# Software-pipelining the split products of layers 1 and 2 across VectorE and TensorE, with chunk 0's layer 0 moved to VectorE

A Trainium2 kernel in raw Bass, reviewed for correctness before it was run.

## The reference

~~~python
import numpy as np
import jax
import jax.numpy as jnp
def _softmax(x, axis=-1):
    return jax.nn.softmax(x, axis=axis)
def _gelu(x):
    return jax.nn.gelu(x, approximate=True)
def _silu(x):
    return jax.nn.silu(x)
def _sigmoid(x):
    return jax.nn.sigmoid(x)
def _layernorm(x, axis=-1, eps=1e-05):
    m = jnp.mean(x, axis=axis, keepdims=True)
    v = jnp.var(x, axis=axis, keepdims=True)
    return (x - m) / jnp.sqrt(v + eps)
def _scatter_add(tgt, idx, src, axis=0):
    return tgt.at[idx].add(src)
def _segment_sum(src, seg, n):
    return jax.ops.segment_sum(src, seg, n)
kernel_name = 'mk_dlrm_tower_d1_rec_r8_fc60b7'
def setup_inputs(seed: int=0):
    np.random.seed(seed)
    _w = jnp.asarray
    def _rec_inputs():
        import jax
        import jax.numpy as jnp
        _tk = jax.random.key(seed)
        dense_ctx = jax.random.normal(jax.random.fold_in(_tk, 190), (512, 16), jnp.float32)
        ids = jnp.stack([jax.random.randint(jax.random.fold_in(_tk, 200 + f), (512,), 0, v, jnp.int32) for f, v in enumerate([1250, 1000, 1250, 125000, 1250, 1000, 12500, 1000, 12500, 1000, 1250, 1250, 1000, 1000, 125000, 1250, 1250, 1000, 1250, 1250, 1000, 1250, 12500, 125000, 125000, 1250, 1000, 1000, 125000, 125000, 1000, 12500, 125000, 12500, 1250, 1000, 12500, 125000, 12500])], axis=1)
        tbl_0 = 0.05 * jax.random.normal(jax.random.fold_in(_tk, 500 + 0), (1250, 16), jnp.float32)
        tbl_1 = 0.05 * jax.random.normal(jax.random.fold_in(_tk, 500 + 1), (1000, 16), jnp.float32)
        tbl_2 = 0.05 * jax.random.normal(jax.random.fold_in(_tk, 500 + 2), (1250, 16), jnp.float32)
        tbl_3 = 0.05 * jax.random.normal(jax.random.fold_in(_tk, 500 + 3), (125000, 16), jnp.float32)
        tbl_4 = 0.05 * jax.random.normal(jax.random.fold_in(_tk, 500 + 4), (1250, 16), jnp.float32)
        tbl_5 = 0.05 * jax.random.normal(jax.random.fold_in(_tk, 500 + 5), (1000, 16), jnp.float32)
        tbl_6 = 0.05 * jax.random.normal(jax.random.fold_in(_tk, 500 + 6), (12500, 16), jnp.float32)
        tbl_7 = 0.05 * jax.random.normal(jax.random.fold_in(_tk, 500 + 7), (1000, 16), jnp.float32)
        tbl_8 = 0.05 * jax.random.normal(jax.random.fold_in(_tk, 500 + 8), (12500, 16), jnp.float32)
        tbl_9 = 0.05 * jax.random.normal(jax.random.fold_in(_tk, 500 + 9), (1000, 16), jnp.float32)
        tbl_10 = 0.05 * jax.random.normal(jax.random.fold_in(_tk, 500 + 10), (1250, 16), jnp.float32)
        tbl_11 = 0.05 * jax.random.normal(jax.random.fold_in(_tk, 500 + 11), (1250, 16), jnp.float32)
        tbl_12 = 0.05 * jax.random.normal(jax.random.fold_in(_tk, 500 + 12), (1000, 16), jnp.float32)
        tbl_13 = 0.05 * jax.random.normal(jax.random.fold_in(_tk, 500 + 13), (1000, 16), jnp.float32)
        tbl_14 = 0.05 * jax.random.normal(jax.random.fold_in(_tk, 500 + 14), (125000, 16), jnp.float32)
        tbl_15 = 0.05 * jax.random.normal(jax.random.fold_in(_tk, 500 + 15), (1250, 16), jnp.float32)
        tbl_16 = 0.05 * jax.random.normal(jax.random.fold_in(_tk, 500 + 16), (1250, 16), jnp.float32)
        tbl_17 = 0.05 * jax.random.normal(jax.random.fold_in(_tk, 500 + 17), (1000, 16), jnp.float32)
        tbl_18 = 0.05 * jax.random.normal(jax.random.fold_in(_tk, 500 + 18), (1250, 16), jnp.float32)
        tbl_19 = 0.05 * jax.random.normal(jax.random.fold_in(_tk, 500 + 19), (1250, 16), jnp.float32)
        tbl_20 = 0.05 * jax.random.normal(jax.random.fold_in(_tk, 500 + 20), (1000, 16), jnp.float32)
        tbl_21 = 0.05 * jax.random.normal(jax.random.fold_in(_tk, 500 + 21), (1250, 16), jnp.float32)
        tbl_22 = 0.05 * jax.random.normal(jax.random.fold_in(_tk, 500 + 22), (12500, 16), jnp.float32)
        tbl_23 = 0.05 * jax.random.normal(jax.random.fold_in(_tk, 500 + 23), (125000, 16), jnp.float32)
        tbl_24 = 0.05 * jax.random.normal(jax.random.fold_in(_tk, 500 + 24), (125000, 16), jnp.float32)
        tbl_25 = 0.05 * jax.random.normal(jax.random.fold_in(_tk, 500 + 25), (1250, 16), jnp.float32)
        tbl_26 = 0.05 * jax.random.normal(jax.random.fold_in(_tk, 500 + 26), (1000, 16), jnp.float32)
        tbl_27 = 0.05 * jax.random.normal(jax.random.fold_in(_tk, 500 + 27), (1000, 16), jnp.float32)
        tbl_28 = 0.05 * jax.random.normal(jax.random.fold_in(_tk, 500 + 28), (125000, 16), jnp.float32)
        tbl_29 = 0.05 * jax.random.normal(jax.random.fold_in(_tk, 500 + 29), (125000, 16), jnp.float32)
        tbl_30 = 0.05 * jax.random.normal(jax.random.fold_in(_tk, 500 + 30), (1000, 16), jnp.float32)
        tbl_31 = 0.05 * jax.random.normal(jax.random.fold_in(_tk, 500 + 31), (12500, 16), jnp.float32)
        tbl_32 = 0.05 * jax.random.normal(jax.random.fold_in(_tk, 500 + 32), (125000, 16), jnp.float32)
        tbl_33 = 0.05 * jax.random.normal(jax.random.fold_in(_tk, 500 + 33), (12500, 16), jnp.float32)
        tbl_34 = 0.05 * jax.random.normal(jax.random.fold_in(_tk, 500 + 34), (1250, 16), jnp.float32)
        tbl_35 = 0.05 * jax.random.normal(jax.random.fold_in(_tk, 500 + 35), (1000, 16), jnp.float32)
        tbl_36 = 0.05 * jax.random.normal(jax.random.fold_in(_tk, 500 + 36), (12500, 16), jnp.float32)
        tbl_37 = 0.05 * jax.random.normal(jax.random.fold_in(_tk, 500 + 37), (125000, 16), jnp.float32)
        tbl_38 = 0.05 * jax.random.normal(jax.random.fold_in(_tk, 500 + 38), (12500, 16), jnp.float32)
        _rk = jax.random.fold_in(_tk, 7)
        W_top1 = 0.0606339 * jax.random.normal(jax.random.fold_in(_tk, 801), (272, 512), jnp.float32)
        W_top2 = 0.0441942 * jax.random.normal(jax.random.fold_in(_tk, 802), (512, 256), jnp.float32)
        W_top3 = 0.0625 * jax.random.normal(jax.random.fold_in(_tk, 803), (256, 1), jnp.float32)
        b_top1 = jnp.zeros((512,), jnp.float32)
        b_top2 = jnp.zeros((256,), jnp.float32)
        return (dense_ctx, ids, tbl_0, tbl_1, tbl_2, tbl_3, tbl_4, tbl_5, tbl_6, tbl_7, tbl_8, tbl_9, tbl_10, tbl_11, tbl_12, tbl_13, tbl_14, tbl_15, tbl_16, tbl_17, tbl_18, tbl_19, tbl_20, tbl_21, tbl_22, tbl_23, tbl_24, tbl_25, tbl_26, tbl_27, tbl_28, tbl_29, tbl_30, tbl_31, tbl_32, tbl_33, tbl_34, tbl_35, tbl_36, tbl_37, tbl_38, W_top1, b_top1, W_top2, b_top2, W_top3)
    dense_ctx, ids, tbl_0, tbl_1, tbl_2, tbl_3, tbl_4, tbl_5, tbl_6, tbl_7, tbl_8, tbl_9, tbl_10, tbl_11, tbl_12, tbl_13, tbl_14, tbl_15, tbl_16, tbl_17, tbl_18, tbl_19, tbl_20, tbl_21, tbl_22, tbl_23, tbl_24, tbl_25, tbl_26, tbl_27, tbl_28, tbl_29, tbl_30, tbl_31, tbl_32, tbl_33, tbl_34, tbl_35, tbl_36, tbl_37, tbl_38, W_top1, b_top1, W_top2, b_top2, W_top3 = _rec_inputs()
    def _L0_rec_setup():
        import jax, jax.numpy as jnp
        import numpy as np
        B, F, D = (1024, 39, 16)
        HIDDEN = [128, 128, 128]
        def _cin(x, Ws, bs):
            F0 = x.shape[1]
            h = x
            outs = []
            n = len(Ws)
            for i, (W, b) in enumerate(zip(Ws, bs)):
                L = W.shape[-1]
                Fk = h.shape[1]
                Wr = W.reshape(F0, Fk, L)
                z = jnp.einsum('bfd,bgd->bfgd', x, h)
                cur = jax.nn.relu(jnp.einsum('bfgd,fgl->bld', z, Wr) + b[None, :, None])
                if i != n - 1:
                    h = cur[:, :L // 2]
                    direct = cur[:, L // 2:]
                else:
                    direct = cur
                outs.append(direct)
            return jnp.concatenate(outs, axis=1).sum(-1)
        key = jax.random.key(seed)
        ks = jax.random.split(key, 8)
        x = jax.random.normal(ks[0], (B, F, D), dtype=jnp.float32)
        field_nums = [F]
        Ws, bs = ([], [])
        for i, L in enumerate(HIDDEN):
            fan_in = field_nums[0] * field_nums[-1]
            lim = np.sqrt(6.0 / fan_in)
            Ws.append(jax.random.uniform(ks[1 + i], (fan_in, L), jnp.float32, -lim, lim))
            bs.append(jnp.zeros((L,), jnp.float32))
            field_nums.append(L // 2)
        return {'x': x, 'W0': Ws[0], 'W1': Ws[1], 'W2': Ws[2], 'b0': bs[0], 'b1': bs[1], 'b2': bs[2]}
    _L0_rec_all = _L0_rec_setup()
    _L0_rec_in = {k: v for k, v in _L0_rec_all.items() if k in ('W0', 'W1', 'W2', 'b0', 'b1', 'b2')}
    del _L0_rec_all
    return {'dense_ctx': dense_ctx, 'ids': ids, 'tbl_0': tbl_0, 'tbl_1': tbl_1, 'tbl_2': tbl_2, 'tbl_3': tbl_3, 'tbl_4': tbl_4, 'tbl_5': tbl_5, 'tbl_6': tbl_6, 'tbl_7': tbl_7, 'tbl_8': tbl_8, 'tbl_9': tbl_9, 'tbl_10': tbl_10, 'tbl_11': tbl_11, 'tbl_12': tbl_12, 'tbl_13': tbl_13, 'tbl_14': tbl_14, 'tbl_15': tbl_15, 'tbl_16': tbl_16, 'tbl_17': tbl_17, 'tbl_18': tbl_18, 'tbl_19': tbl_19, 'tbl_20': tbl_20, 'tbl_21': tbl_21, 'tbl_22': tbl_22, 'tbl_23': tbl_23, 'tbl_24': tbl_24, 'tbl_25': tbl_25, 'tbl_26': tbl_26, 'tbl_27': tbl_27, 'tbl_28': tbl_28, 'tbl_29': tbl_29, 'tbl_30': tbl_30, 'tbl_31': tbl_31, 'tbl_32': tbl_32, 'tbl_33': tbl_33, 'tbl_34': tbl_34, 'tbl_35': tbl_35, 'tbl_36': tbl_36, 'tbl_37': tbl_37, 'tbl_38': tbl_38, 'W_top1': W_top1, 'b_top1': b_top1, 'W_top2': W_top2, 'b_top2': b_top2, 'W_top3': W_top3, 'L0_rec_W0': _L0_rec_in['W0'], 'L0_rec_W1': _L0_rec_in['W1'], 'L0_rec_W2': _L0_rec_in['W2'], 'L0_rec_b0': _L0_rec_in['b0'], 'L0_rec_b1': _L0_rec_in['b1'], 'L0_rec_b2': _L0_rec_in['b2']}
def reference(dense_ctx, ids, tbl_0, tbl_1, tbl_2, tbl_3, tbl_4, tbl_5, tbl_6, tbl_7, tbl_8, tbl_9, tbl_10, tbl_11, tbl_12, tbl_13, tbl_14, tbl_15, tbl_16, tbl_17, tbl_18, tbl_19, tbl_20, tbl_21, tbl_22, tbl_23, tbl_24, tbl_25, tbl_26, tbl_27, tbl_28, tbl_29, tbl_30, tbl_31, tbl_32, tbl_33, tbl_34, tbl_35, tbl_36, tbl_37, tbl_38, W_top1, b_top1, W_top2, b_top2, W_top3, L0_rec_W0, L0_rec_W1, L0_rec_W2, L0_rec_b0, L0_rec_b1, L0_rec_b2):
    import jax
    import jax.numpy as jnp
    def _L0_rec_ref(x, W0, W1, W2, b0, b1, b2):
        import jax, jax.numpy as jnp
        import numpy as np
        B, F, D = (1024, 39, 16)
        HIDDEN = [128, 128, 128]
        def _cin(x, Ws, bs):
            F0 = x.shape[1]
            h = x
            outs = []
            n = len(Ws)
            for i, (W, b) in enumerate(zip(Ws, bs)):
                L = W.shape[-1]
                Fk = h.shape[1]
                Wr = W.reshape(F0, Fk, L)
                z = jnp.einsum('bfd,bgd->bfgd', x, h)
                cur = jax.nn.relu(jnp.einsum('bfgd,fgl->bld', z, Wr) + b[None, :, None])
                if i != n - 1:
                    h = cur[:, :L // 2]
                    direct = cur[:, L // 2:]
                else:
                    direct = cur
                outs.append(direct)
            return jnp.concatenate(outs, axis=1).sum(-1)
        return _cin(x, [W0, W1, W2], [b0, b1, b2])
    e = jnp.stack([tbl_0[ids[:, 0]], tbl_1[ids[:, 1]], tbl_2[ids[:, 2]], tbl_3[ids[:, 3]], tbl_4[ids[:, 4]], tbl_5[ids[:, 5]], tbl_6[ids[:, 6]], tbl_7[ids[:, 7]], tbl_8[ids[:, 8]], tbl_9[ids[:, 9]], tbl_10[ids[:, 10]], tbl_11[ids[:, 11]], tbl_12[ids[:, 12]], tbl_13[ids[:, 13]], tbl_14[ids[:, 14]], tbl_15[ids[:, 15]], tbl_16[ids[:, 16]], tbl_17[ids[:, 17]], tbl_18[ids[:, 18]], tbl_19[ids[:, 19]], tbl_20[ids[:, 20]], tbl_21[ids[:, 21]], tbl_22[ids[:, 22]], tbl_23[ids[:, 23]], tbl_24[ids[:, 24]], tbl_25[ids[:, 25]], tbl_26[ids[:, 26]], tbl_27[ids[:, 27]], tbl_28[ids[:, 28]], tbl_29[ids[:, 29]], tbl_30[ids[:, 30]], tbl_31[ids[:, 31]], tbl_32[ids[:, 32]], tbl_33[ids[:, 33]], tbl_34[ids[:, 34]], tbl_35[ids[:, 35]], tbl_36[ids[:, 36]], tbl_37[ids[:, 37]], tbl_38[ids[:, 38]]], axis=1)
    z = _L0_rec_ref(e, L0_rec_W0, L0_rec_W1, L0_rec_W2, L0_rec_b0, L0_rec_b1, L0_rec_b2)
    z = z.reshape(z.shape[0], -1)
    h = jnp.concatenate([z, dense_ctx], axis=1)
    h = jnp.maximum(h @ W_top1 + b_top1, 0.0)
    h = jnp.maximum(h @ W_top2 + b_top2, 0.0)
    y = h @ W_top3
    return y
_drawn_inputs = setup_inputs
def setup_inputs(seed=0):
    import zlib
    import numpy as np
    out = dict(_drawn_inputs(seed))
    spreads = {'b_top1': (0.0, 2.0),
     'b_top2': (0.0, 2.0),
     'L0_rec_b0': (0.0, 0.331),
     'L0_rec_b1': (0.0, 0.487),
     'L0_rec_b2': (0.0, 0.8)}
    factors = {'tbl_0': 8.0,
     'tbl_1': 8.0,
     'tbl_2': 8.0,
     'tbl_3': 8.0,
     'tbl_4': 8.0,
     'tbl_5': 8.0,
     'tbl_6': 8.0,
     'tbl_7': 8.0,
     'tbl_8': 8.0,
     'tbl_9': 8.0,
     'tbl_10': 8.0,
     'tbl_11': 8.0,
     'tbl_12': 8.0,
     'tbl_13': 8.0,
     'tbl_14': 8.0,
     'tbl_15': 8.0,
     'tbl_16': 8.0,
     'tbl_17': 8.0,
     'tbl_18': 8.0,
     'tbl_19': 8.0,
     'tbl_20': 8.0,
     'tbl_21': 8.0,
     'tbl_22': 8.0,
     'tbl_23': 8.0,
     'tbl_24': 8.0,
     'tbl_25': 8.0,
     'tbl_26': 8.0,
     'tbl_27': 8.0,
     'tbl_28': 8.0,
     'tbl_29': 8.0,
     'tbl_30': 8.0,
     'tbl_31': 8.0,
     'tbl_32': 8.0,
     'tbl_33': 8.0,
     'tbl_34': 8.0,
     'tbl_35': 8.0,
     'tbl_36': 8.0,
     'tbl_37': 8.0,
     'tbl_38': 8.0,
     'L0_rec_W0': 8.0,
     'L0_rec_W1': 5.653,
     'L0_rec_W2': 4.807,
     'dense_ctx': 8.0}
    for name, (base, spread) in spreads.items():
        noise = np.random.default_rng([zlib.crc32(name.encode()), seed]).standard_normal(out[name].shape)
        drawn = base * np.exp(spread * noise) if base else spread * noise
        out[name] = jnp.asarray(drawn.astype(out[name].dtype))
    for name, factor in factors.items():
        out[name] = (out[name] * factor).astype(out[name].dtype)
    return out
~~~

## The kernel before

This version passed the check below.

~~~python
from contextlib import ExitStack
from itertools import cycle
import concourse.bass as bass
import concourse.mybir as mybir
F32 = mybir.dt.float32
F32R = mybir.dt.float32r
I32 = mybir.dt.int32
ALU = mybir.AluOpType
ACT = mybir.ActivationFunctionType
AX_X = mybir.AxisListType.X
P = 128
F = 39
D = 16
B = 512
CB = 32
CN = CB * D
CHUNKS = B // CB
PAIRS = CHUNKS // 2
HALF = 64
L = 128
OFFS = 20
J0 = 3
R0 = J0 * F
T0 = -(-OFFS // J0)
R0_LAST = (OFFS - J0 * (T0 - 1)) * F
T1 = -(-F // 2)
G = 4
H = 2
NG1 = -(-T1 // G)
K0 = -(-T0 // H)
XROWS = 60
NG = 10
GF = P // CB
DOUBLE = 2
C_RING = 4
HL_RING = 2
HL0_RING = K0
TOP = 512
TOP2 = 256
DENSE = 16
def build(nc, table, ids, bases, w0a, w0b, w1s, w1f, w2s, w2f, biases, denseT, wt1, bt1, wt2, bt2, wt3, out):
    ctx = ExitStack()
    with ctx:
        def sb(name, shape, dt=F32):
            return ctx.enter_context(nc.sbuf_tensor(name, shape, dt))
        def bank(name):
            return ctx.enter_context(nc.psum_tensor(name, [P, CN], F32))
        def sem(name):
            return ctx.enter_context(nc.semaphore(name))
        xT = [nc.dram_tensor(f"xT{q}", [XROWS, CN], F32, kind="Internal") for q in range(2)]
        ids_sb = sb("ids_sb", [P, CHUNKS * NG], I32)
        bases_sb = sb("bases_sb", [P, NG], I32)
        rows_sb = sb("rows_sb", [P, 2, NG], I32)
        emb = sb("emb", [P, 2, NG, D])
        xa = sb("xa", [R0, CN])
        xb = sb("xb", [R0, T0, CN])
        xrep = sb("xrep", [P, NG1 + DOUBLE, G, CN])
        zf = sb("zf", [P, C_RING, H, CN])
        hl = sb("hl", [P, HL_RING, 2, H, CN], F32R)
        z0 = sb("z0", [R0, 2, H, CN])
        hl0 = sb("hl0", [R0, HL0_RING, 2, H, CN], F32R)
        w0_sb = sb("w0_sb", [R0, 2, T0, L], F32R)
        w1_sb = sb("w1_sb", [P, 2, NG1, H, L], F32R)
        w2_sb = sb("w2_sb", [P, 2, NG1, H, L], F32R)
        w1f_sb = sb("w1f_sb", [P, NG1, H, L])
        w2f_sb = sb("w2f_sb", [P, NG1, H, L])
        bias_sb = sb("bias_sb", [P, 3])
        direct01 = sb("direct01", [P, 2, CN])
        direct2 = sb("direct2", [P, CN])
        sums01 = sb("sums01", [P, B])
        sums2 = sb("sums2", [P, B])
        dense_sb = sb("dense_sb", [DENSE, B])
        wt1_sb = sb("wt1_sb", [P, 2, TOP])
        wt1d_sb = sb("wt1d_sb", [DENSE, TOP])
        wt2_sb = sb("wt2_sb", [P, TOP // P, TOP2])
        wt3_sb = sb("wt3_sb", [P, TOP2 // P])
        bt1_sb = sb("bt1_sb", [P, TOP // P])
        bt2_sb = sb("bt2_sb", [P, TOP2 // P])
        w0_in0 = z0[:, 0].rearrange("p h n -> p (h n)")[:, 0:T0 * L]
        w0_in1 = z0[:, 1].rearrange("p h n -> p (h n)")[:, 0:T0 * L]
        zf_flat = zf[:].rearrange("p r h n -> p (r h n)")
        NW = NG1 * H * L
        w1_in_sb = zf_flat[:, 0:NW]
        w2_in_sb = zf_flat[:, NW:2 * NW]
        top1 = zf_flat[:, 0:TOP // P * B].rearrange("p (m b) -> p m b", b=B)
        top2 = zf_flat[:, TOP // P * B:(TOP + TOP2) // P * B].rearrange("p (m b) -> p m b", b=B)
        y_sb = zf_flat[0:1, (TOP + TOP2) // P * B:((TOP + TOP2) // P + 1) * B]
        acc = [bank("acc0"), bank("acc1")]
        h1 = bank("h1")
        h2 = bank("h2")
        zs = ctx.enter_context(nc.psum_tensor("zs", [P, 2, H, CN], F32))
        ids_in = sem("ids_in")
        small_in = sem("small_in")
        w0_in = sem("w0_in")
        w12_in = sem("w12_in")
        top_in = sem("top_in")
        w_step = sem("w_step")
        rows_ready = sem("rows_ready")
        gathers_begun = sem("gathers_begun")
        copies_begun = sem("copies_begun")
        gathered = [sem(f"gathered{q}") for q in range(2)]
        xT_written = [sem(f"xT_written{q}") for q in range(2)]
        x0_loaded = sem("x0_loaded")
        xrep_loaded = [sem(f"xrep_loaded{g}") for g in range(NG1 + DOUBLE)]
        zf_made = sem("zf_made")
        zf_free = sem("zf_free")
        zs_made = sem("zs_made")
        hi_made = sem("hi_made")
        lo_made = sem("lo_made")
        hl_free = sem("hl_free")
        z0_made = sem("z0_made")
        hi0_made = sem("hi0_made")
        lo0_made = sem("lo0_made")
        hl0_free = sem("hl0_free")
        h1_ready = sem("h1_ready")
        h2_ready = sem("h2_ready")
        direct01_ready = sem("direct01_ready")
        direct2_ready = sem("direct2_ready")
        sums01_done = sem("sums01_done")
        sums2_done = sem("sums2_done")
        top_done = sem("top_done")
        top_relu = sem("top_relu")
        y_done = sem("y_done")
        y_out = sem("y_out")
        block = ctx.enter_context(nc.Block())
        def group(layer, c, g):
            return c * (2 * NG1) + ((layer - 1) * NG1 + g)
        def over_pairs(eng, pair):
            pair(0, True, False)
            with eng.Fori(1, PAIRS - 1) as i:
                pair(i, False, False)
            pair(PAIRS - 1, False, True)
        def known(c, *values):
            return isinstance(c, int) and c in values
        def xrep_slot(q, g):
            return q * DOUBLE + g if g < DOUBLE else g + DOUBLE
        def tiles0(k):
            return min(H, T0 - H * k)
        @block.sync
        def _(sp):
            sp.dma_start(ids_sb[:], ids).then_inc(ids_in, 16)
            sp.dma_start(bases_sb[:], bases).then_inc(ids_in, 16)
            sp.dma_start(bias_sb[:], biases).then_inc(small_in, 16)
            sp.dma_start(w0_in0, w0a.rearrange("p t l -> p (t l)")).then_inc(w0_in, 16)
            sp.dma_start(w0_in1, w0b.rearrange("p t l -> p (t l)")).then_inc(w0_in, 16)
            sp.dma_start(w1_in_sb, w1s).then_inc(w12_in, 16)
            sp.dma_start(w2_in_sb, w2s).then_inc(w12_in, 16)
            def transpose_x(i, q):
                sp.wait_ge(gathered[q], (i + 1) * (NG * 16))
                sp.sem_inc(copies_begun, 1)
                if not known(i, 0):
                    sp.wait_ge(x0_loaded, (i * 2 + q - 1) * (2 * J0 * 16))
                    sp.sem_inc(copies_begun, 1)
                    for g in range(NG1):
                        sp.wait_ge(xrep_loaded[xrep_slot(q, g)], (i if g < DOUBLE else i * 2 + q - 1) * 32)
                        sp.sem_inc(copies_begun, 1)
                for row0, rows in ((0, F), (F, XROWS - F)):
                    for a in range(GF):
                        n = (rows - 1 - a) // GF + 1
                        dst = bass.AP(tensor=xT[q], offset=(row0 + a) * CN,
                                      ap=[[D, CB], [GF * CN, n], [1, D]])
                        sp.dma_start(dst, emb[a * CB:(a + 1) * CB, q, 0:n, :]).then_inc(xT_written[q], 16)
                sp.wait_ge(xT_written[q], (i + 1) * (2 * GF * 16))
                sp.sem_inc(copies_begun, 1)
            def load_x0(i, q):
                c = i * 2 + q
                if not known(c, 0):
                    sp.wait_ge(z0_made, c * K0)
                for j in range(J0):
                    rows = slice(j * F, (j + 1) * F)
                    sp.dma_start(xa[rows, :], xT[q].ap()[0:F, :]).then_inc(x0_loaded, 16)
                    window = bass.AP(tensor=xT[q], offset=j * CN, ap=[[CN, F], [J0 * CN, T0], [1, CN]])
                    sp.dma_start(xb[rows, :, :], window).then_inc(x0_loaded, 16)
            def load_xrep(i, q, groups):
                c = i * 2 + q
                for g in groups:
                    back = 2 if g < DOUBLE else 1
                    if not (isinstance(c, int) and c < back):
                        sp.wait_ge(zf_made, group(2, c - back, g + 1))
                    for a in range(2):
                        src = bass.AP(tensor=xT[q], offset=(2 * G * g + a) * CN,
                                      ap=[[0, HALF], [2 * CN, G], [1, CN]])
                        slot = xrep_slot(q, g)
                        sp.dma_start(xrep[a * HALF:(a + 1) * HALF, slot, :, :], src).then_inc(xrep_loaded[slot], 16)
            early, late = range(DOUBLE), range(DOUBLE, NG1)
            transpose_x(0, 0)
            load_x0(0, 0)
            load_xrep(0, 0, range(NG1))
            sp.dma_start(w1f_sb[:].rearrange("p g h l -> p (g h l)"), w1f).then_inc(w12_in, 16)
            sp.dma_start(w2f_sb[:].rearrange("p g h l -> p (g h l)"), w2f).then_inc(w12_in, 16)
            transpose_x(0, 1)
            load_x0(0, 1)
            sp.dma_start(dense_sb[:], denseT).then_inc(top_in, 16)
            sp.dma_start(wt1_sb[0:HALF, 0, :], wt1[HALF:P, :]).then_inc(top_in, 16)
            sp.dma_start(wt1_sb[HALF:P, 0, :], wt1[0:HALF, :]).then_inc(top_in, 16)
            sp.dma_start(wt1_sb[:, 1, :], wt1[P:2 * P, :]).then_inc(top_in, 16)
            sp.dma_start(wt1d_sb[:], wt1[2 * P:, :]).then_inc(top_in, 16)
            sp.dma_start(wt2_sb[:], wt2.rearrange("(k p) n -> p k n", p=P)).then_inc(top_in, 16)
            sp.dma_start(wt3_sb[:], wt3).then_inc(top_in, 16)
            sp.dma_start(bt1_sb[:], bt1).then_inc(top_in, 16)
            sp.dma_start(bt2_sb[:], bt2).then_inc(top_in, 16)
            def pair(i, first, last):
                for q in range(2):
                    if last and q == 1:
                        break
                    i1, q1 = (i, 1) if q == 0 else (i + 1, 0)
                    load_xrep(i1, q1, early)
                    if not last:
                        transpose_x(i + 1, q)
                        load_x0(i + 1, q)
                    load_xrep(i1, q1, late)
            over_pairs(sp, pair)
            sp.wait_ge(y_done, 1)
            sp.dma_start(out.rearrange("b o -> o b"), y_sb).then_inc(y_out, 16)
            sp.wait_ge(y_out, 16)
        @block.gpsimd
        def _(pool):
            def gather(i, q):
                if not known(i, 0):
                    pool.wait_ge(xT_written[q], i * (2 * GF * 16))
                pool.tensor_tensor(rows_sb[:, q, :], ids_sb[:, bass.ds((i * 2 + q) * NG, NG)],
                                   bases_sb[:], ALU.add).then_inc(rows_ready, 1)
                pool.wait_ge(rows_ready, i * 2 + (q + 1))
                pool.sem_inc(gathers_begun, 1)
                for g in range(NG):
                    n = min(P, (F - GF * g) * CB)
                    pool.indirect_dma_start(
                        out=emb[0:n, q, g, :], out_offset=None, in_=table,
                        in_offset=bass.IndirectOffsetOnAxis(ap=rows_sb[0:n, q, g:g + 1], axis=0),
                    ).then_inc(gathered[q], 16)
            def layer0(i, q):
                c = i * 2 + q
                def product(k):
                    n, at = tiles0(k), c * K0 + k
                    if not (isinstance(at, int) and at < 2):
                        pool.wait_ge(lo0_made, at - 1)
                    pool.tensor_tensor(z0[:, k % 2, 0:n, :], xb[:, H * k:H * k + n, :],
                                       xa[:].unsqueeze(1).to_broadcast([R0, n, CN]),
                                       ALU.mult).then_inc(z0_made, 1)
                def rest(k):
                    n = tiles0(k)
                    pool.wait_ge(hi0_made, c * K0 + (k + 1))
                    pool.tensor_tensor(hl0[:, k, 1, 0:n, :], z0[:, k % 2, 0:n, :],
                                       hl0[:, k, 0, 0:n, :].bitcast(F32),
                                       ALU.subtract).then_inc(lo0_made, 1)
                pool.wait_ge(x0_loaded, (c + 1) * (2 * J0 * 16))
                for k in range(K0):
                    product(k)
                    if k:
                        rest(k - 1)
                rest(K0 - 1)
            pool.wait_ge(ids_in, 32)
            gather(0, 0)
            gather(0, 1)
            pool.wait_ge(w_step, 3)
            def pair(i, first, last):
                for q in range(2):
                    layer0(i, q)
                    if not last:
                        gather(i + 1, q)
            over_pairs(pool, pair)
        @block.vector
        def _(dve):
            h_of = {1: h1, 2: h2}
            def products(dst, layer, c, q, g, half, made):
                in0 = xrep[:, xrep_slot(q, g), half * H:(half + 1) * H, :]
                dve.tensor_tensor(dst, in0, h_of[layer][:].unsqueeze(1).to_broadcast([P, H, CN]),
                                  ALU.mult).then_inc(made, 1)
            def group_products(layer, c, q, g):
                at = group(layer, c, g)
                if not (isinstance(at, int) and at < 2):
                    dve.wait_ge(lo_made, at - 1)
                products(zs[:, g_of[0] % 2], layer, c, q, g, 0, zs_made)
                dve.wait_ge(zf_free, at + 1)
                products(zf[:, g_of[0] % C_RING], layer, c, q, g, 1, zf_made)
                slot = g_of[0] % HL_RING
                dve.wait_ge(hi_made, at + 1)
                dve.tensor_tensor(hl[:, slot, 1], zs[:, g_of[0] % 2], hl[:, slot, 0].bitcast(F32),
                                  ALU.subtract).then_inc(lo_made, 1)
                g_of[0] += 1
            def sum_over_d(sums, direct, c, done):
                dve.tensor_reduce(sums[:, bass.ds(c * CB, CB)],
                                  direct.rearrange("p (b d) -> p b d", d=D), AX_X,
                                  ALU.add).then_inc(done, 1)
            def layer2_sums(c):
                dve.wait_ge(direct2_ready, c + 1)
                sum_over_d(sums2, direct2[:], c, sums2_done)
            def split_weights(dst, src, step):
                hi, lo = dst
                dve.tensor_copy(hi, src).then_inc(w_step, 1)
                dve.wait_ge(w_step, step + 1)
                dve.tensor_tensor(lo, src, hi.bitcast(F32), ALU.subtract).then_inc(w_step, 1)
            dve.wait_ge(w0_in, 32)
            dve.tensor_tensor(w0_in0, w0_in0, w0_in1, ALU.add).then_inc(w_step, 1)
            dve.wait_ge(w_step, 1)
            flat0 = [w0_sb[:, s].rearrange("p t l -> p (t l)") for s in range(2)]
            split_weights(flat0, w0_in0, 1)
            dve.wait_ge(w12_in, 64)
            for n, (w, src) in enumerate(((w1_sb, w1_in_sb), (w2_sb, w2_in_sb))):
                split_weights([w[:, s].rearrange("p g h l -> p (g h l)") for s in range(2)], src, 3 + 2 * n)
            dve.wait_ge(w_step, 7)
            g_of = [0]
            def pair(i, first, last):
                for q in range(2):
                    c = i * 2 + q
                    dve.wait_ge(h1_ready, (c + 1) * 2)
                    for g in range(NG1):
                        dve.wait_ge(xrep_loaded[xrep_slot(q, g)], (i + 1 if g < DOUBLE else c + 1) * 32)
                        group_products(1, c, q, g)
                    if not (first and q == 0):
                        layer2_sums(c - 1)
                    dve.wait_ge(h2_ready, (c + 1) * 2)
                    for g in range(NG1):
                        group_products(2, c, q, g)
                        if g == 1:
                            dve.wait_ge(direct01_ready, (c + 1) * 2)
                            sum_over_d(sums01, direct01[:, q], c, sums01_done)
            over_pairs(dve, pair)
            layer2_sums(CHUNKS - 1)
        @block.tensor
        def _(pe):
            pe.sem_inc(zf_free, C_RING)
            pe.sem_inc(hl_free, HL_RING)
            pe.sem_inc(hl0_free, HL0_RING)
            banks = cycle(acc)
            g_of = [0]
            def layer0(c, bank_read):
                bank = next(banks)
                if bank_read is not None:
                    pe.wait_ge(*bank_read)
                for k in range(K0):
                    n = tiles0(k)
                    pe.wait_ge(hi0_made, c * K0 + (k + 1))
                    for part_w, part_z in ((1, 0), (0, 0), (0, 1)):
                        if part_z:
                            pe.wait_ge(lo0_made, c * K0 + (k + 1))
                        for u in range(n):
                            t = H * k + u
                            rows = R0_LAST if t == T0 - 1 else R0
                            mm = pe.matmul(bank[:], w0_sb[0:rows, part_w, t, :], hl0[0:rows, k, part_z, u, :],
                                           start=(t == 0 and part_w == 1),
                                           stop=(t == T0 - 1 and part_z == 1))
                    mm.then_inc(hl0_free, 1)
            def layer12(layer, c, bank_read):
                w, wf = ((w1_sb, w1f_sb), (w2_sb, w2f_sb))[layer - 1]
                bank = next(banks)
                pe.wait_ge(*bank_read)
                for g in range(NG1):
                    at = group(layer, c, g)
                    pe.wait_ge(zf_made, at + 1)
                    for u in range(H):
                        rows = HALF if g == NG1 - 1 and u == H - 1 else P
                        mm = pe.matmul(bank[:], wf[0:rows, g, u, :], zf[0:rows, g_of[0] % C_RING, u, :],
                                       start=(g == 0 and u == 0), stop=False)
                    mm.then_inc(zf_free, 1)
                    pe.wait_ge(hi_made, at + 1)
                    slot = g_of[0] % HL_RING
                    for part_w, part_z in ((1, 0), (0, 0), (0, 1)):
                        if part_z:
                            pe.wait_ge(lo_made, at + 1)
                        for u in range(H):
                            mm = pe.matmul(bank[:], w[:, part_w, g, u, :], hl[:, slot, part_z, u, :],
                                           start=False, stop=(g == NG1 - 1 and u == H - 1 and part_z == 1))
                    mm.then_inc(hl_free, 1)
                    g_of[0] += 1
            pe.wait_ge(w_step, 7)
            layer0(0, None)
            def pair(i, first, last):
                for q in range(2):
                    c = i * 2 + q
                    end = last and q == 1
                    layer12(1, c, (w12_in, 64) if first and q == 0 else (direct01_ready, c * 2 + 1))
                    if not end:
                        layer0(c + 1, (direct01_ready, 1) if first and q == 0 else (direct2_ready, c))
                    layer12(2, c, (direct2_ready, c) if end else (direct01_ready, c * 2 + 2))
            over_pairs(pe, pair)
            pe.wait_ge(top_in, 9 * 16)
            pe.wait_ge(sums01_done, CHUNKS)
            pe.wait_ge(sums2_done, CHUNKS)
            for m in range(TOP // P):
                cols = slice(m * P, (m + 1) * P)
                pe.matmul(zs[:, m // 2, m % 2, :], wt1_sb[:, 0, cols], sums01[:], start=True, stop=False)
                pe.matmul(zs[:, m // 2, m % 2, :], wt1_sb[:, 1, cols], sums2[:], start=False, stop=False)
                pe.matmul(zs[:, m // 2, m % 2, :], wt1d_sb[:, cols], dense_sb[:], start=False,
                          stop=True).then_inc(top_done, 1)
            pe.wait_ge(direct2_ready, CHUNKS)
            for k in range(TOP // P):
                pe.wait_ge(top_relu, k + 1)
                for m in range(TOP2 // P):
                    mm = pe.matmul(acc[m][:], wt2_sb[:, k, m * P:(m + 1) * P], top1[:, k, :],
                                   start=(k == 0), stop=(k == TOP // P - 1))
                    if k == TOP // P - 1:
                        mm.then_inc(top_done, 1)
            for k in range(TOP2 // P):
                pe.wait_ge(top_relu, TOP // P + k + 1)
                mm = pe.matmul(zs[0:1, 0, 0, :], wt3_sb[:, k:k + 1], top2[:, k, :],
                               start=(k == 0), stop=(k == TOP2 // P - 1))
            mm.then_inc(top_done, 1)
        @block.scalar
        def _(act):
            lo, hi = slice(0, HALF), slice(HALF, P)
            banks = cycle(acc)
            g_of = [0]
            def relu(dst, src, rows, layer):
                return act.activation(dst, src, ACT.Relu, bias=bias_sb[rows, layer:layer + 1])
            def split0(c, k):
                n = tiles0(k)
                act.wait_ge(hl0_free, c * K0 + (k + 1))
                act.wait_ge(z0_made, c * K0 + (k + 1))
                act.copy(hl0[:, k, 0, 0:n, :], z0[:, k % 2, 0:n, :]).then_inc(hi0_made, 1)
            def split12(layer, c, g):
                at = group(layer, c, g)
                act.wait_ge(hl_free, at + 1)
                act.wait_ge(zs_made, at + 1)
                act.copy(hl[:, g_of[0] % HL_RING, 0], zs[:, g_of[0] % 2]).then_inc(hi_made, 1)
                g_of[0] += 1
            def layer0(c, q):
                bank = next(banks)
                act.wait_ge(hl0_free, HL0_RING + (c + 1) * K0)
                if not known(c, 0):
                    act.wait_ge(zf_made, group(1, c - 1, NG1))
                relu(h1[lo, :], bank[lo, :], lo, 0).then_inc(h1_ready, 1)
                relu(h1[hi, :], bank[lo, :], lo, 0).then_inc(h1_ready, 1)
                if not known(c, 0, 1):
                    act.wait_ge(sums01_done, c - 1)
                relu(direct01[hi, q, :], bank[hi, :], hi, 0).then_inc(direct01_ready, 1)
            def layer1(c, q):
                bank = next(banks)
                act.wait_ge(hl_free, group(1, c, NG1) + HL_RING)
                if not known(c, 0):
                    act.wait_ge(zf_made, group(2, c - 1, NG1))
                relu(h2[lo, :], bank[lo, :], lo, 1).then_inc(h2_ready, 1)
                relu(h2[hi, :], bank[lo, :], lo, 1).then_inc(h2_ready, 1)
                relu(direct01[lo, q, :], bank[hi, :], hi, 1).then_inc(direct01_ready, 1)
            def layer2(c, bank):
                act.wait_ge(hl_free, group(2, c, NG1) + HL_RING)
                if not known(c, 0):
                    act.wait_ge(sums2_done, c)
                relu(direct2[:], bank[:], slice(0, P), 2).then_inc(direct2_ready, 1)
            act.wait_ge(small_in, 16)
            for k in range(K0):
                split0(0, k)
            layer0(0, 0)
            split0(1, 0)
            split0(1, 1)
            layer2_bank = [None]
            def pair(i, first, last):
                for q in range(2):
                    c = i * 2 + q
                    end = last and q == 1
                    for g in range(NG1):
                        split12(1, c, g)
                        if g in (1, 3) and not end:
                            split0(c + 1, 2 + g // 2)
                        if g == 3 and not (first and q == 0):
                            layer2(c - 1, layer2_bank[0])
                    layer1(c, q)
                    for g in range(NG1):
                        split12(2, c, g)
                        if g == 2 and not end:
                            layer0(c + 1, 1 - q)
                        if g in (2, 4) and not last:
                            split0(c + 2, g // 2 - 1)
                    layer2_bank[0] = next(banks)
            over_pairs(act, pair)
            layer2(CHUNKS - 1, layer2_bank[0])
            act.wait_ge(top_in, 9 * 16)
            for m in range(TOP // P):
                act.wait_ge(top_done, m + 1)
                act.activation(top1[:, m, :], zs[:, m // 2, m % 2, :], ACT.Relu,
                               bias=bt1_sb[:, m:m + 1]).then_inc(top_relu, 1)
            for m in range(TOP2 // P):
                act.wait_ge(top_done, TOP // P + m + 1)
                act.activation(top2[:, m, :], acc[m][:], ACT.Relu,
                               bias=bt2_sb[:, m:m + 1]).then_inc(top_relu, 1)
            act.wait_ge(top_done, TOP // P + TOP2 // P + 1)
            act.copy(y_sb, zs[0:1, 0, 0, :]).then_inc(y_done, 1)
def kernel(**inputs):
    import numpy as np
    import concourse.bacc as bacc
    from concourse.bass_utils import run_bass_kernel_spmd
    a = {n: np.asarray(v) for n, v in inputs.items()}
    tables = [a[f"tbl_{f}"] for f in range(F)]
    first_row = np.cumsum([0] + [t.shape[0] for t in tables[:-1]])
    ids = np.zeros((B, NG * GF), np.int32)
    ids[:, :F] = a["ids"]
    ids = ids.reshape(CHUNKS, CB, NG, GF).transpose(3, 1, 0, 2).reshape(P, CHUNKS * NG)
    bases = np.zeros(NG * GF, np.int32)
    bases[:F] = first_row
    bases = np.repeat(bases.reshape(NG, GF).T, CB, axis=0)
    w0 = a["L0_rec_W0"].reshape(F, F, L)
    w0a = np.zeros((J0, F, T0, L), w0.dtype)
    w0b = np.zeros((J0, F, T0, L), w0.dtype)
    f = np.arange(F)
    for k in range(OFFS):
        t, j = divmod(k, J0)
        w0a[j, :, t] = w0[f, (f + k) % F]
        if k:
            w0b[j, :, t] = w0[(f + k) % F, f]
    w12 = []
    for name in ("L0_rec_W1", "L0_rec_W2"):
        w = np.zeros((NG1 * G * P, L), a[name].dtype)
        w[:F * HALF] = a[name]
        w = w.reshape(NG1, 2, H, P, L).transpose(1, 3, 0, 2, 4).reshape(2, P, NG1 * H * L)
        w12.append((w[0], w[1]))
    arrays = {
        "table": np.concatenate(tables, axis=0),
        "ids": ids,
        "bases": bases,
        "w0a": w0a.reshape(R0, T0, L),
        "w0b": w0b.reshape(R0, T0, L),
        "w1s": w12[0][0],
        "w1f": w12[0][1],
        "w2s": w12[1][0],
        "w2f": w12[1][1],
        "biases": np.stack([a["L0_rec_b0"], a["L0_rec_b1"], a["L0_rec_b2"]], axis=1),
        "denseT": a["dense_ctx"].T,
        "wt1": a["W_top1"],
        "bt1": a["b_top1"].reshape(TOP // P, P).T,
        "wt2": a["W_top2"],
        "bt2": a["b_top2"].reshape(TOP2 // P, P).T,
        "wt3": a["W_top3"].reshape(TOP2 // P, P).T,
    }
    arrays = {n: np.ascontiguousarray(v) for n, v in arrays.items()}
    nc = bacc.Bacc("TRN2", target_bir_lowering=False, num_devices=1)
    args = {n: nc.dram_tensor(n, v.shape, mybir.dt.from_np(v.dtype), kind="ExternalInput").ap()
            for n, v in arrays.items()}
    y = nc.dram_tensor("y", (B, 1), F32, kind="ExternalOutput").ap()
    build(nc, out=y, **args)
    r = run_bass_kernel_spmd(nc, [arrays], core_ids=[0])
    return r.results[0]["y"]
~~~

## The change

The change removes stalls in which VectorE and TensorE wait for ScalarE's high-part copy. VectorE now makes the plain product `zf` first, then the `zs` product, and computes the low part of the previous group one group late. TensorE likewise runs the low pass of group g-1 after the high passes of group g. At start-up VectorE does layer 0 of chunk 0 while GpSimd goes on gathering, the remaining weight loads are issued earlier, and the `sums01` reduction moves to the next chunk.

~~~diff
--- before.py
+++ after.py
@@ -135,8 +135,17 @@
         def xrep_slot(q, g):
             return q * DOUBLE + g if g < DOUBLE else g + DOUBLE
         def tiles0(k):
             return min(H, T0 - H * k)
+        def product0(eng, k):
+            n = tiles0(k)
+            eng.tensor_tensor(z0[:, k % 2, 0:n, :], xb[:, H * k:H * k + n, :],
+                              xa[:].unsqueeze(1).to_broadcast([R0, n, CN]), ALU.mult).then_inc(z0_made, 1)
+        def rest0(eng, c, k):
+            n = tiles0(k)
+            eng.wait_ge(hi0_made, c * K0 + (k + 1))
+            eng.tensor_tensor(hl0[:, k, 1, 0:n, :], z0[:, k % 2, 0:n, :], hl0[:, k, 0, 0:n, :].bitcast(F32),
+                              ALU.subtract).then_inc(lo0_made, 1)
         @block.sync
         def _(sp):
             sp.dma_start(ids_sb[:], ids).then_inc(ids_in, 16)
             sp.dma_start(bases_sb[:], bases).then_inc(ids_in, 16)
@@ -144,8 +153,10 @@
             sp.dma_start(w0_in0, w0a.rearrange("p t l -> p (t l)")).then_inc(w0_in, 16)
             sp.dma_start(w0_in1, w0b.rearrange("p t l -> p (t l)")).then_inc(w0_in, 16)
             sp.dma_start(w1_in_sb, w1s).then_inc(w12_in, 16)
             sp.dma_start(w2_in_sb, w2s).then_inc(w12_in, 16)
+            sp.dma_start(w1f_sb[:].rearrange("p g h l -> p (g h l)"), w1f).then_inc(w12_in, 16)
+            sp.dma_start(w2f_sb[:].rearrange("p g h l -> p (g h l)"), w2f).then_inc(w12_in, 16)
             def transpose_x(i, q):
                 sp.wait_ge(gathered[q], (i + 1) * (NG * 16))
                 sp.sem_inc(copies_begun, 1)
                 if not known(i, 0):
@@ -185,10 +196,8 @@
             early, late = range(DOUBLE), range(DOUBLE, NG1)
             transpose_x(0, 0)
             load_x0(0, 0)
             load_xrep(0, 0, range(NG1))
-            sp.dma_start(w1f_sb[:].rearrange("p g h l -> p (g h l)"), w1f).then_inc(w12_in, 16)
-            sp.dma_start(w2f_sb[:].rearrange("p g h l -> p (g h l)"), w2f).then_inc(w12_in, 16)
             transpose_x(0, 1)
             load_x0(0, 1)
             sp.dma_start(dense_sb[:], denseT).then_inc(top_in, 16)
             sp.dma_start(wt1_sb[0:HALF, 0, :], wt1[HALF:P, :]).then_inc(top_in, 16)
@@ -229,34 +238,22 @@
                         in_offset=bass.IndirectOffsetOnAxis(ap=rows_sb[0:n, q, g:g + 1], axis=0),
                     ).then_inc(gathered[q], 16)
             def layer0(i, q):
                 c = i * 2 + q
-                def product(k):
-                    n, at = tiles0(k), c * K0 + k
-                    if not (isinstance(at, int) and at < 2):
-                        pool.wait_ge(lo0_made, at - 1)
-                    pool.tensor_tensor(z0[:, k % 2, 0:n, :], xb[:, H * k:H * k + n, :],
-                                       xa[:].unsqueeze(1).to_broadcast([R0, n, CN]),
-                                       ALU.mult).then_inc(z0_made, 1)
-                def rest(k):
-                    n = tiles0(k)
-                    pool.wait_ge(hi0_made, c * K0 + (k + 1))
-                    pool.tensor_tensor(hl0[:, k, 1, 0:n, :], z0[:, k % 2, 0:n, :],
-                                       hl0[:, k, 0, 0:n, :].bitcast(F32),
-                                       ALU.subtract).then_inc(lo0_made, 1)
                 pool.wait_ge(x0_loaded, (c + 1) * (2 * J0 * 16))
                 for k in range(K0):
-                    product(k)
+                    pool.wait_ge(lo0_made, c * K0 + k - 1)
+                    product0(pool, k)
                     if k:
-                        rest(k - 1)
-                rest(K0 - 1)
+                        rest0(pool, c, k - 1)
+                rest0(pool, c, K0 - 1)
             pool.wait_ge(ids_in, 32)
             gather(0, 0)
             gather(0, 1)
-            pool.wait_ge(w_step, 3)
             def pair(i, first, last):
                 for q in range(2):
-                    layer0(i, q)
+                    if not (first and q == 0):
+                        layer0(i, q)
                     if not last:
                         gather(i + 1, q)
             over_pairs(pool, pair)
         @block.vector
@@ -267,25 +264,29 @@
                 dve.tensor_tensor(dst, in0, h_of[layer][:].unsqueeze(1).to_broadcast([P, H, CN]),
                                   ALU.mult).then_inc(made, 1)
             def group_products(layer, c, q, g):
                 at = group(layer, c, g)
+                dve.wait_ge(zf_free, at + 1)
+                products(zf[:, g_of[0] % C_RING], layer, c, q, g, 1, zf_made)
                 if not (isinstance(at, int) and at < 2):
                     dve.wait_ge(lo_made, at - 1)
                 products(zs[:, g_of[0] % 2], layer, c, q, g, 0, zs_made)
-                dve.wait_ge(zf_free, at + 1)
-                products(zf[:, g_of[0] % C_RING], layer, c, q, g, 1, zf_made)
-                slot = g_of[0] % HL_RING
-                dve.wait_ge(hi_made, at + 1)
-                dve.tensor_tensor(hl[:, slot, 1], zs[:, g_of[0] % 2], hl[:, slot, 0].bitcast(F32),
+                g_of[0] += 1
+            def group_rest(layer, c, g, back):
+                n = g_of[0] - 1 - back
+                dve.wait_ge(hi_made, group(layer, c, g) + 1)
+                dve.tensor_tensor(hl[:, n % HL_RING, 1], zs[:, n % 2], hl[:, n % HL_RING, 0].bitcast(F32),
                                   ALU.subtract).then_inc(lo_made, 1)
-                g_of[0] += 1
             def sum_over_d(sums, direct, c, done):
                 dve.tensor_reduce(sums[:, bass.ds(c * CB, CB)],
                                   direct.rearrange("p (b d) -> p b d", d=D), AX_X,
                                   ALU.add).then_inc(done, 1)
             def layer2_sums(c):
                 dve.wait_ge(direct2_ready, c + 1)
                 sum_over_d(sums2, direct2[:], c, sums2_done)
+            def layer01_sums(c, q):
+                dve.wait_ge(direct01_ready, (c + 1) * 2)
+                sum_over_d(sums01, direct01[:, q], c, sums01_done)
             def split_weights(dst, src, step):
                 hi, lo = dst
                 dve.tensor_copy(hi, src).then_inc(w_step, 1)
                 dve.wait_ge(w_step, step + 1)
@@ -294,29 +295,44 @@
             dve.tensor_tensor(w0_in0, w0_in0, w0_in1, ALU.add).then_inc(w_step, 1)
             dve.wait_ge(w_step, 1)
             flat0 = [w0_sb[:, s].rearrange("p t l -> p (t l)") for s in range(2)]
             split_weights(flat0, w0_in0, 1)
+            def chunk0_layer0():
+                dve.wait_ge(x0_loaded, 2 * J0 * 16)
+                dve.wait_ge(w_step, 7)
+                product0(dve, 0)
+                product0(dve, 1)
+                for k in range(K0):
+                    rest0(dve, 0, k)
+                    if k + 2 < K0:
+                        dve.wait_ge(lo0_made, k + 1)
+                        product0(dve, k + 2)
             dve.wait_ge(w12_in, 64)
             for n, (w, src) in enumerate(((w1_sb, w1_in_sb), (w2_sb, w2_in_sb))):
                 split_weights([w[:, s].rearrange("p g h l -> p (g h l)") for s in range(2)], src, 3 + 2 * n)
-            dve.wait_ge(w_step, 7)
+            chunk0_layer0()
             g_of = [0]
             def pair(i, first, last):
                 for q in range(2):
                     c = i * 2 + q
                     dve.wait_ge(h1_ready, (c + 1) * 2)
                     for g in range(NG1):
                         dve.wait_ge(xrep_loaded[xrep_slot(q, g)], (i + 1 if g < DOUBLE else c + 1) * 32)
                         group_products(1, c, q, g)
+                        if g:
+                            group_rest(1, c, g - 1, 1)
+                    group_rest(1, c, NG1 - 1, 0)
                     if not (first and q == 0):
                         layer2_sums(c - 1)
+                        layer01_sums(c - 1, 1 - q)
                     dve.wait_ge(h2_ready, (c + 1) * 2)
                     for g in range(NG1):
                         group_products(2, c, q, g)
-                        if g == 1:
-                            dve.wait_ge(direct01_ready, (c + 1) * 2)
-                            sum_over_d(sums01, direct01[:, q], c, sums01_done)
+                        if g:
+                            group_rest(2, c, g - 1, 1)
+                    group_rest(2, c, NG1 - 1, 0)
             over_pairs(dve, pair)
+            layer01_sums(CHUNKS - 1, 1)
             layer2_sums(CHUNKS - 1)
         @block.tensor
         def _(pe):
             pe.sem_inc(zf_free, C_RING)
@@ -344,26 +360,32 @@
             def layer12(layer, c, bank_read):
                 w, wf = ((w1_sb, w1f_sb), (w2_sb, w2f_sb))[layer - 1]
                 bank = next(banks)
                 pe.wait_ge(*bank_read)
+                def split_pass(g, back, part_w, part_z):
+                    slot = (g_of[0] - 1 - back) % HL_RING
+                    for u in range(H):
+                        mm = pe.matmul(bank[:], w[:, part_w, g, u, :], hl[:, slot, part_z, u, :],
+                                       start=False, stop=(g == NG1 - 1 and u == H - 1 and part_z == 1))
+                    return mm
+                def rest_pass(g, back):
+                    pe.wait_ge(lo_made, group(layer, c, g) + 1)
+                    split_pass(g, back, 0, 1).then_inc(hl_free, 1)
                 for g in range(NG1):
                     at = group(layer, c, g)
                     pe.wait_ge(zf_made, at + 1)
                     for u in range(H):
                         rows = HALF if g == NG1 - 1 and u == H - 1 else P
                         mm = pe.matmul(bank[:], wf[0:rows, g, u, :], zf[0:rows, g_of[0] % C_RING, u, :],
                                        start=(g == 0 and u == 0), stop=False)
                     mm.then_inc(zf_free, 1)
+                    g_of[0] += 1
                     pe.wait_ge(hi_made, at + 1)
-                    slot = g_of[0] % HL_RING
-                    for part_w, part_z in ((1, 0), (0, 0), (0, 1)):
-                        if part_z:
-                            pe.wait_ge(lo_made, at + 1)
-                        for u in range(H):
-                            mm = pe.matmul(bank[:], w[:, part_w, g, u, :], hl[:, slot, part_z, u, :],
-                                           start=False, stop=(g == NG1 - 1 and u == H - 1 and part_z == 1))
-                    mm.then_inc(hl_free, 1)
-                    g_of[0] += 1
+                    split_pass(g, 0, 1, 0)
+                    split_pass(g, 0, 0, 0)
+                    if g:
+                        rest_pass(g - 1, 1)
+                rest_pass(NG1 - 1, 0)
             pe.wait_ge(w_step, 7)
             layer0(0, None)
             def pair(i, first, last):
                 for q in range(2):
~~~

## The check

The check is the build for the chip, then a run in the instruction-level simulator with its race detector on. The run must end, and the outputs must be finite and agree with the reference within bounds. The ways it can end:

A. it passes
B. a data race: two accesses to the same memory (SBUF, PSUM or DRAM) that nothing orders, a PSUM bank conflict among them
C. a semaphore race: a wait that different increments can meet, or an increment or clear that is not ordered with a wait and can change what the wait sees
D. deadlock or hang: instructions wait on each other for ever, whether the build finds the cycle, the simulator stops, or the run times out
E. NaN or inf turns up in an output or on the way
F. wrong values: finite, but they differ from the reference by more than the check allows
G. a read of memory that was never written or still holds another tile's data, or an access out of bounds
H. the build refuses the kernel: no space, an operand or instruction that the hardware rules do not allow, or a check of the builder such as low-precision accumulation
I. the chip stops the program with an error

## The review, before the run

**`xrep` reuse (least trust).** VectorE reads each `xrep` slot twice per group: half 1 into `zf` and half 0 into `zs`. SP refills the whole slot (`xrep[a * HALF:(a + 1) * HALF, slot, :, :]`) after `sp.wait_ge(zf_made, group(2, c - back, g + 1))`.

In the old order `zs` came first and `zf` second. On an in-order engine, `zf_made` therefore proved that both reads were over. The new `group_products` issues `products(zf..., 1, zf_made)` first, then waits on `lo_made`, then issues `products(zs..., 0, zs_made)`. SP's wait is unchanged.

Take c=1, g=2 in the first pair. Slot 4 is single-buffered (`g + DOUBLE`), so back=1 and the wait is `zf_made >= group(2, 0, 3) = 8`. The eighth increment comes from the `zf` product of layer 2, group 2 of chunk 0. The `zs` product of that same group still has to read `xrep[:, 4, 0:2, :]`.

SP's earlier waits do not cover this read. `load_x0(1, 0)` waits for `z0_made >= 8`, which depends only on layer 0 of chunks 0 and 1. Nothing orders the DMA write against the `zs` read. The same holds for g=3 (wait 9), g=4 (wait 10) and every later chunk.

The early slots (g<2, back=2) are covered. SP has already waited for `zf_made` of the last layer-2 group of chunk c-2 in the preceding late load, and that group follows the `zs` reads of groups 0 and 1.

**Other users of `zf_made`.**
- h1: ACT's `layer0(c+1)` runs after `split12(2, c, 2)`, whose `zs_made` wait covers every layer-1 `zs` read. Safe.
- h2: `layer1(c)` waits for `hl_free` at `group(1, c, NG1) + HL_RING`, which goes through PE's `lo_made` waits past all `zs` products of chunk c-1. Safe.

**`zs`/`hl` rings.**
- `zs[at%2]` is rewritten after `lo_made >= at-1`. That is the rest of group at-2, which itself waited for ACT's copy. Safe.
- `hl` slot n is rewritten after `hl_free >= n+1`. With 2 initial credits this means PE's low pass of group n-2. Safe.
- Slot arithmetic: VectorE uses `g_of[0] - 1 - back` and PE the same after its increment, and 20 groups per pair keeps the ring phases. Safe.

**Deadlock.** ACT copy(at) needs PE low(at-2). That sits in PE iteration at-1, needing hi(at-1) and VectorE rest(at-2), both earlier. Each layer drains with `group_rest(..., NG1 - 1, 0)` and `rest_pass(NG1 - 1, 0)`. No cycle.

**Chunk 0 on VectorE.**
- `x0_loaded >= 96` is six DMAs. Chunk 1's loads wait for `z0_made >= 4`, so they cannot help meet it.
- `w_step >= 7` protects the weight staging in `z0` and `zf`.
- GpSimd starts chunk 1 with `lo0_made >= 3`, then 4. VectorE's fourth `z0_made` precedes its third `lo0_made`, so the increments of the two engines are ordered.
- Dropping GpSimd's `w_step` wait is covered by this chain.

**`direct01`/`sums01`.**
- `layer01_sums(c-1, 1-q)` waits for 2c, met by ACT's `layer1(c-1)`.
- ACT's `layer0(c+1)` needs `sums01_done >= c`, given before layer 2 of chunk c.
- Sixteen sums in all, the last after the loop. Safe.

**Build, PSUM, numerics.** Eight banks as before. ACT and VectorE touch different `zs` halves when they overlap. `w12_in` still totals 64. `start` and `stop` stay on the first and last matmul. Only the accumulation order changes slightly.

In real time the refill is issued as the roughly 1 µs `zs` product begins, so the next chunk's rows or mixed rows are possible. A race detector should object before any output is compared.

Chances: A 5%, B 89%, C 2%, D 1%, E 0.5%, F 1.5%, G 0.5%, H 0.4%, I 0.1%.

Forecast: B.

## The result

The version failed with a data race.

~~~text
RaceCondition: Single-core race (core 0)
WRITE(xrep) without proper synchronization with prior op READ(xrep) which is DVE instruction #37, but this WRITE is only synchronized with DVE instructions through #36. The current op is SDMA packets on HWDGE queue of SP (qSPDynamicHW) engines 0,1,2,3,4,5,6,7,8,9,10,11,12,13,14,15 (#74 on engine 0).
Prior Instruction I-818 : DVE TensorTensor wait:S[lo_made]>=6 out=[dt.float32@zs_set+1024:[[2048, 128], [1, 1024]]] in=[dt.float32@xrep_set+8192:[[14336, 128], [1, 1024]], dt.float32@h2_set:[[512, 128], [0, 2], [1, 512]]] op=AluOpType.mult  update:S[zs_made]++1
Current Instruction I-153 :  SP DMACopy wait:S[zf_made]>=8 out=[dt.float32@xrep_set+8192:[[14336, 64], [512, 4], [1, 512]]] in=[dt.float32@xT1_set+8192:[[0, 64], [1024, 4], [1, 512]]] queue=qSPDynamicHW mode=Copy oob_is_err=True cce_op=AluOpType.bypass single_packet=False ant_dge_precooked=False  update:S[xrep_loaded4]+=16
~~~

## The repair

A later version passed the same check. Against the failing version:

~~~diff
--- before.py
+++ after.py
@@ -187,7 +187,7 @@
                 for g in groups:
                     back = 2 if g < DOUBLE else 1
                     if not (isinstance(c, int) and c < back):
-                        sp.wait_ge(zf_made, group(2, c - back, g + 1))
+                        sp.wait_ge(zs_made, group(2, c - back, g + 1))
                     for a in range(2):
                         src = bass.AP(tensor=xT[q], offset=(2 * G * g + a) * CN,
                                       ap=[[0, HALF], [2 * CN, G], [1, CN]])
@@ -440,7 +440,7 @@
                 bank = next(banks)
                 act.wait_ge(hl0_free, HL0_RING + (c + 1) * K0)
                 if not known(c, 0):
-                    act.wait_ge(zf_made, group(1, c - 1, NG1))
+                    act.wait_ge(zs_made, group(1, c - 1, NG1))
                 relu(h1[lo, :], bank[lo, :], lo, 0).then_inc(h1_ready, 1)
                 relu(h1[hi, :], bank[lo, :], lo, 0).then_inc(h1_ready, 1)
                 if not known(c, 0, 1):
@@ -450,7 +450,7 @@
                 bank = next(banks)
                 act.wait_ge(hl_free, group(1, c, NG1) + HL_RING)
                 if not known(c, 0):
-                    act.wait_ge(zf_made, group(2, c - 1, NG1))
+                    act.wait_ge(zs_made, group(2, c - 1, NG1))
                 relu(h2[lo, :], bank[lo, :], lo, 1).then_inc(h2_ready, 1)
                 relu(h2[hi, :], bank[lo, :], lo, 1).then_inc(h2_ready, 1)
                 relu(direct01[lo, q, :], bank[hi, :], hi, 1).then_inc(direct01_ready, 1)
~~~

## Which parts matter

Each of these was run through the same check:

- only the part of the repair at lines 190 to 190 (from `sp.wait_ge(zf_made, group(2, c - back, g + 1))`) of the failing version: passed the check
- only the part of the repair at lines 443 to 443 (from `act.wait_ge(zf_made, group(1, c - 1, NG1))`) of the failing version: failed with a data race, as before
- only the part of the repair at lines 453 to 453 (from `act.wait_ge(zf_made, group(2, c - 1, NG1))`) of the failing version: failed with a data race, as before

## Why

**The fault.** VectorE multiplies each group's `xrep` slot twice, one half into `zf` and the other into `zs`. SP refills the whole slot after `sp.wait_ge(zf_made, group(2, c - back, g + 1))`.

Before the change, `group_products` issued the `zs` product first and the `zf` product second. The `zf_made` increment therefore came from the later of the two reads and vouched for both. The change puts `products(zf[:, g_of[0] % C_RING], layer, c, q, g, 1, zf_made)` ahead of `products(zs[:, g_of[0] % 2], layer, c, q, g, 0, zs_made)`. `zf_made` now fires when one read of the slot is still to come, and SP's wait was left as it stood.

**The message, counted out.** Here `NG1` is 5, so group (2, 0, 2) has index 0·10 + 5 + 2 = 7.
- The read is I-818. Its `lo_made>=6` is `at - 1` with at = 7. `xrep_set+8192` is slot 4 (`g + DOUBLE` with g = 2) times 2048 elements. `zs_set+1024` is `zs` half 7 % 2 = 1.
- The write is I-153. `zf_made>=8` is `group(2, 0, 3)`, so it is the refill for chunk 1, g = 2. Its source `xT1_set+8192` has row 2·4·2 = 16, times 512, which agrees.
- VectorE executes 7 weight instructions, 8 for chunk 0's layer 0 and 15 for layer 1, which makes 30. Layer 2 then gives `zf`, `zs` (31, 32), `zf`, `zs`, rest (33 to 35), `zf` (36), `zs` (37). The eighth `zf_made` comes from #36 and the unordered read is #37, as the tool says.

SP's preceding waits do not help. In `transpose_x(1, 0)` they concern gathers and completed DMAs, and in `load_x0(1, 0)` they concern layer 0 products.

By the same reading, g = 3 and g = 4 and the later chunks are exposed too. The tool's message names one case.

**The repair.** Line 190 decides: alone it passed, and each of the other two lines alone failed as before. Waiting for `zs_made` at the same count makes SP wait for the second read. Both semaphores rise once per group, so the number needs no change. The `zf` read of the group is earlier on the same engine and is covered as well. This is a cure: the DMA really is held until both reads are over.

**Lines with no part in it.** The changes at lines 443 and 453, in ACT's waits before rewriting `h1` and `h2`, are not needed for the check; no run removed those waits. The code shows other cover:
- ACT's `layer0(c + 1)` follows `split12(2, c, 2)`, whose `zs_made` wait lies beyond all layer 1 products of chunk c.
- `layer1(c)` follows copies that waited for `zs_made` of the layer 1 groups of chunk c, later than every layer 2 product of chunk c-1.

With `zs_made` in those two lines, each names the last read directly.

**Not settled.** No run separates the early slots (g < `DOUBLE`) from the late ones. The review's argument that the early slots were already covered by the previous late load agrees with the code, but a repair confined to the late slots is not run.

## On a chip

It would be a real hazard on a chip: nothing in the code holds the refill until the `zs` product has read the slot, so that product could take the next chunk's rows and give finite wrong values. The DMA and VectorE pages of the Trainium skill put an HWDGE first byte at about 0.6 µs and the fp32 `tensor_tensor` add at (N+151)/0.96 ns; borrowing that formula for this 1024-element multiply gives about 1.2 µs, so overlap is plausible. No chip run is shown, so how often it would strike is unknown.

## The review in hindsight

The review forecast B and named the very accesses the tool reported: slot 4, chunk 1, g = 2, `zf_made` at 8, and the `zs` read of the same group. The deciding step was to ask what `zf_made` proved in the old order ("`zf_made` therefore proved that both reads were over") and then whether the reordered `group_products` still proved it.

It did not stop at that line, and listed ACT's two waits on `zf_made`, judging the `h1` and `h2` waits covered by other semaphores. (TensorE's wait on `zf_made`, which it did not list, guards only the reading of `zf`, and that still holds.) The part runs bear that out, since line 190 alone passes.

One small gap: of SP's waits before the refill it closed only `load_x0(1, 0)` and did not mention those in `transpose_x(1, 0)`. They wait on gathers and on finished DMAs, so they do not order the `zs` read and the conclusion stands.

## What to carry to other kernels

When two compute instructions of one engine read the same buffer and only one semaphore releases it, the release must prove both reads over: it can come from the later of the two, from a compute instruction or a drain after it on that engine, or from an instruction that another engine issues after waiting for one of these. A change that swaps their order must therefore move the wait or the increment to the instruction that is now the later, to a compute instruction or a drain after it, or to an instruction that another engine issues after waiting for one of these, unless another wait already orders its read. After any reordering, list every wait on each semaphore whose producer moved, and write down which reads that count still proves finished. Some of those waits may be backed by other waits, as `h1` and `h2` were here, but each needs its own check.
